# A change to a kernel

A Trainium2 kernel in Tile for eight cores. Each change is traced through the code before it is run; then its result is given, and at the end why.

## The inputs

From the reference program:

~~~python
kernel_name = 'mk_seq_preln_d2_jaxref_r8_c6674a'
~~~

The reference program's inputs, by name, type and shape, before any split over the cores:

~~~text
L0_attn_x: bfloat16 [32, 256, 128]
L0_attn_Wkqv: bfloat16 [16, 128, 264]
L0_attn_bkqv: bfloat16 [16, 264]
L0_attn_Wp: bfloat16 [128, 128]
L0_attn_bp: bfloat16 [128]
L0_ffn_gate_w: bfloat16 [16, 128]
L0_ffn_e_bias: bfloat16 [16]
L0_ffn_gate_proj: bfloat16 [16, 64, 128]
L0_ffn_up_proj: bfloat16 [16, 64, 128]
L0_ffn_down_proj: bfloat16 [16, 128, 64]
L0_ffn_shared_gate_w: bfloat16 [64, 128]
L0_ffn_shared_up_w: bfloat16 [64, 128]
L0_ffn_shared_down_w: bfloat16 [128, 64]
L1_attn_wq: bfloat16 [128, 128]
L1_attn_wk: bfloat16 [128, 128]
L1_attn_wv: bfloat16 [128, 128]
L1_attn_wo: bfloat16 [128, 128]
L1_ffn_w1: bfloat16 [128, 512]
L1_ffn_b1: bfloat16 [512]
L1_ffn_w2: bfloat16 [512, 128]
L1_ffn_b2: bfloat16 [128]
~~~

## The kernel

This version passes the check below.

~~~python
import math
from concourse import mybir
import concourse.bass as bass
dt = mybir.dt
A = mybir.AluOpType
AF = mybir.ActivationFunctionType
AX = mybir.AxisListType
BF = dt.bfloat16
F32 = dt.float32
NB = 4
NT = 2
H = 16
def input_shard_spec():
    return {"L0_attn_x": (("core_a", "core_b", "hbm"), None, None)}
def kernel(tc, ins, outs):
    nc = tc.nc
    V, S, G, T = nc.vector, nc.scalar, nc.gpsimd, nc.tensor
    out = outs[0]
    from contextlib import ExitStack
    with ExitStack() as es:
        es.enter_context(nc.allow_low_precision(reason="bf16 operands"))
        wp = es.enter_context(tc.sbuf_pool(name="w", bufs=1))
        sb = es.enter_context(tc.sbuf_pool(name="sb", bufs=2))
        ps = es.enter_context(tc.psum_pool(name="ps", bufs=1))
        def big(name="big"):
            return ps.tile([128, 1024], F32, name=name, tag="big", bufs=2)
        def qs(name="qs", dtype=F32):
            return ps.tile([128, 512 if dtype == F32 else 1024], dtype, name=name, tag="qs", bufs=2)
        def sm(name="sm", dtype=F32):
            return ps.tile([128, 512 if dtype == F32 else 1024], dtype, name=name, tag="sm", bufs=1)
        def acc(name="acc"):
            return ps.tile([128, 512], F32, name=name, tag="acc", bufs=1)
        nc.scalar.preload_act_table_set("exp_and_others")
        x0 = wp.tile([128, NB, NT, 128], BF, name="x0")
        xin = ins["L0_attn_x"].rearrange("b (t p) d -> p b t d", p=128)
        wkqv = sb.tile([128, H, 264], BF, name="wkqv", tag="hp", bufs=2)
        wsrc = ins["L0_attn_Wkqv"].rearrange("h d e -> d h e")
        nc.sync.dma_start(out=x0[:, 0:2], in_=xin[:, 0:2])
        nc.sync.dma_start(out=wkqv[:, 0:4], in_=wsrc[:, 0:4])
        bq = wp.tile([16, 264], BF, name="bq")
        nc.sync.dma_start(out=bq[:], in_=ins["L0_attn_bkqv"][:, :])
        nc.sync.dma_start(out=wkqv[:, 4:8], in_=wsrc[:, 4:8])
        nc.sync.dma_start(out=x0[:, 2:4], in_=xin[:, 2:4])
        nc.sync.dma_start(out=wkqv[:, 8:12], in_=wsrc[:, 8:12])
        nc.sync.dma_start(out=wkqv[:, 12:16], in_=wsrc[:, 12:16])
        bvr = wp.tile([1, 144], BF, name="bvr")
        G.memset(bvr[:], 0.0)
        nc.sync.dma_start(out=bvr[:, 0:128].rearrange("p (h e) -> p h e", e=8),
                          in_=ins["L0_attn_bkqv"][:, 256:264].unsqueeze(0))
        wpj = wp.tile([128, 128], BF, name="wpj")
        nc.sync.dma_start(out=wpj[:], in_=ins["L0_attn_Wp"][:, :])
        bpr = wp.tile([1, 128], BF, name="bpr")
        nc.sync.dma_start(out=bpr[:], in_=ins["L0_attn_bp"][:].unsqueeze(0))
        gwn = wp.tile([16, 128], BF, name="gwn")
        nc.sync.dma_start(out=gwn[:], in_=ins["L0_ffn_gate_w"][:, :])
        b1n = wp.tile([4, 128], BF, name="b1n")
        nc.sync.dma_start(out=b1n[:], in_=ins["L1_ffn_b1"].rearrange("(c p) -> c p", p=128))
        ebr = wp.tile([128, 16], BF, name="ebr")
        nc.sync.dma_start(out=ebr[:], in_=ins["L0_ffn_e_bias"][:].unsqueeze(0).to_broadcast([128, 16]))
        gpn = sb.tile([128, 8, 128], BF, name="gpn", tag="z2", bufs=3)
        nc.sync.dma_start(out=gpn[:], in_=ins["L0_ffn_gate_proj"].rearrange("(a e) i h -> (e i) a h", e=2))
        upn = sb.tile([128, 8, 128], BF, name="upn", tag="z2", bufs=3)
        nc.sync.dma_start(out=upn[:], in_=ins["L0_ffn_up_proj"].rearrange("(a e) i h -> (e i) a h", e=2))
        dpn = sb.tile([128, 16, 64], BF, name="dpn", tag="z2", bufs=3)
        nc.sync.dma_start(out=dpn[:], in_=ins["L0_ffn_down_proj"].rearrange("e h i -> h e i"))
        sgu = wp.tile([128, 128], BF, name="sgu")
        nc.sync.dma_start(out=sgu[0:64], in_=ins["L0_ffn_shared_gate_w"][:, :])
        nc.sync.dma_start(out=sgu[64:128], in_=ins["L0_ffn_shared_up_w"][:, :])
        sdn = wp.tile([128, 64], BF, name="sdn")
        nc.sync.dma_start(out=sdn[:], in_=ins["L0_ffn_shared_down_w"][:, :])
        wl1 = wp.tile([128, 4, 128], BF, name="wl1")
        for i, n in enumerate(("wq", "wk", "wv", "wo")):
            nc.sync.dma_start(out=wl1[:, i], in_=ins["L1_attn_" + n][:, :])
        w1 = wp.tile([128, 512], BF, name="w1")
        nc.sync.dma_start(out=w1[:], in_=ins["L1_ffn_w1"][:, :])
        w2 = wp.tile([128, 4, 128], BF, name="w2")
        nc.sync.dma_start(out=w2[:], in_=ins["L1_ffn_w2"].rearrange("(c p) d -> p c d", p=128))
        b2r = wp.tile([1, 128], BF, name="b2r")
        nc.sync.dma_start(out=b2r[:], in_=ins["L1_ffn_b2"][:].unsqueeze(0))
        ident = wp.tile([128, 128], BF, name="ident")
        G.memset(ident[:], 1.0)
        G.affine_select(ident[:], ident[:], pattern=[[1, 128]], compare_op=A.is_equal, fill=0.0,
                        base=0, channel_multiplier=-1)
        ones = wp.tile([1, 256], BF, name="ones")
        G.memset(ones[:], 1.0)
        mhalf = wp.tile([128, 2], F32, name="mhalf")
        G.memset(mhalf[:], -0.5)
        epsb = wp.tile([128, 1], F32, name="epsb")
        V.memset(epsb[:], 1e-5)
        warm = wp.tile([128, 512], BF, name="warm")
        V.memset(warm[:], 0.0)
        pwarm = big("pwarm")
        for i in range(9):
            T.matmul(pwarm[:, 0:512], lhsT=warm[:, 0:128], rhs=warm[:])
        lastact = [None]
        fence = {}
        def act_last(i):
            lastact[0] = i
        def after(f, kind):
            if kind not in fence:
                fence[kind] = lastact[0]
            if fence[kind] is None:
                return f()
            with tc.issue_after(fence[kind].ins):
                return f()
        def ln_stats(xt, b0, nb):
            st = sb.tile([128, nb, NT, 6], F32, name="st", bufs=4)
            mv = sb.tile([128, nb, NT, 2], F32, name="mv", bufs=4)
            for b in range(nb):
                for t in range(NT):
                    V.bn_stats(st[:, b, t], xt[:, b0 + b, t])
            for b in range(nb):
                for t in range(NT):
                    V.bn_aggr(mv[:, b, t], st[:, b, t])
            return mv
        def rstd_pool(mv):
            rs = sb.tile([128, NT], F32, name="rs", bufs=4)
            G.tensor_scalar(rs[:], mv[:, 0, :, 1], 1e-5, None, A.add)
            G.tensor_tensor(rs[:], rs[:], mhalf[:], A.pow)
            return rs
        def ln_apply(xt, b, mv, rs, xT, neng, ceng, pt):
            xh = sb.tile([128, NT, 128], BF, name="xh", bufs=3)
            if neng == "act":
                nb_ = sb.tile([128, NT], F32, name="nb_", bufs=3)
                V.scalar_tensor_tensor(nb_[:], mv[:, :, 0], -1.0, rs, A.mult, A.mult)
            for t in range(NT):
                if neng == "act":
                    S.activation(xh[:, t], xt[:, b, t], AF.Identity, bias=nb_[:, t:t + 1], scale=rs[:, t:t + 1])
                else:
                    neng.tensor_scalar(xh[:, t], xt[:, b, t], mv[:, t, 0:1], rs[:, t:t + 1], A.subtract, A.mult)
            for t in range(NT):
                T.transpose(pt[:, 128 * t:128 * t + 128], xh[:, t], ident[:])
            (S.copy if ceng == "act" else V.tensor_copy)(xT[:, 256 * b:256 * b + 256], pt[:, 0:256])
        def layernorm_T(xt, b, xT, neng=None, ceng="dve"):
            mv = ln_stats(xt, b, 1)
            rs = rstd_pool(mv)
            ln_apply(xt, b, mv[:, 0], rs[:], xT, neng or V, ceng, sm("pt", BF))
        x1T = wp.tile([128, 1024], BF, name="x1T")
        for b0 in (0, 2):
            mv = ln_stats(x0, b0, 2)
            rs = sb.tile([128, 2, NT], F32, name="rs0")
            G.tensor_scalar(rs[:], mv[:, :, :, 1], 1e-5, None, A.add)
            powi = G.tensor_tensor(rs[:], rs[:], mhalf[:].unsqueeze(2).to_broadcast([128, 2, NT]), A.pow)
            for b in (b0, b0 + 1):
                ln_apply(x0, b, mv[:, b - b0], rs[:, b - b0], x1T, V, "act", qs("pt0", BF))
        mh = wp.tile([128, H, 128], BF, name="mh")
        qb = wp.tile([128, H], F32, name="qb")
        bqT = wp.tile([128, H], BF, name="bqT")
        pbq = qs("pbq", BF)
        T.transpose(pbq[:, 0:16], bq[:, 128:256], ident[0:16, 0:16])
        V.tensor_copy(bqT[:], pbq[:, 0:16])
        wT = sb.tile([128, H, 2, 128], BF, name="wT", tag="hp", bufs=2)
        def prep_m(g):
            pw = big("pw")
            pwb = pw[:].bitcast(BF)
            for j in range(4):
                for s in range(2):
                    o = (j * 2 + s) * 128
                    T.transpose(pwb[:, o:o + 128], wkqv[:, 4 * g + j, 128 * s:128 * s + 128], ident[:])
            wTg = wT[:, 4 * g:4 * g + 4].rearrange("p a s d -> p (a s d)")
            V.tensor_copy(wTg, pwb[:, 0:1024])
            pm = big("pm")
            for j in range(4):
                h = 4 * g + j
                T.matmul(pm[:, 128 * j:128 * j + 128], lhsT=wT[:, h, 1], rhs=wT[:, h, 0])
            for j in range(4):
                h = 4 * g + j
                T.matmul(pm[:, 512 + j:513 + j], lhsT=wT[:, h, 0], rhs=bqT[:, h:h + 1])
            S.copy(mh[:, 4 * g:4 * g + 4].rearrange("p a d -> p (a d)"), pm[:, 0:512])
            V.tensor_copy(qb[:, 4 * g:4 * g + 4], pm[:, 512:516])
        wv0 = wp.tile([128, 144], BF, name="wv0")
        def prep_v():
            V.tensor_copy(wv0[:, 0:128].rearrange("p (h e) -> p h e", e=8), wkqv[:, :, 256:264])
            V.tensor_copy(wv0[:, 128:144], qb[:])
        ebl = wp.tile([128, NB, NT, H], F32, name="ebl")
        rsum = wp.tile([128, NB * NT], F32, name="rsum")
        va = wp.tile([128, NB, NT, H, 9], BF, name="va")
        lrec = wp.tile([128, NB, NT, H], F32, name="lrec")
        x1 = wp.tile([128, NB, NT, 128], F32, name="x1")
        x2T = wp.tile([128, 1024], BF, name="x2T")
        scale = 1.0 / math.sqrt(128.0)
        def l0_v(b, safe=False):
            pv = qs("pv")
            p3 = pv[:, 0:288].rearrange("p (t c) -> p t c", t=NT)
            for t in range(NT):
                tok = slice(256 * b + 128 * t, 256 * b + 128 * t + 128)
                T.matmul(p3[:, t], lhsT=x1T[:, tok], rhs=wv0[:], start=True, stop=False)
                T.matmul(p3[:, t], lhsT=ones[:, 0:128], rhs=bvr[:], start=False, stop=True)
            pvv = p3[:, :, 0:128].rearrange("p t (h e) -> p t h e", e=8)
            if safe:
                V.tensor_copy(va[:, b, :, :, 0:8], pvv)
                G.memset(va[:, b, :, :, 8:9], 1.0)
            else:
                S.activation(ebl[:, b], p3[:, :, 128:144], AF.Exp, scale=scale)
                V.tensor_tensor(va[:, b, :, :, 0:8], pvv, ebl[:, b].unsqueeze(3).to_broadcast([128, NT, H, 8]), A.mult)
                G.tensor_copy(va[:, b, :, :, 8:9], ebl[:, b].unsqueeze(3))
        qTs = {}
        def l0_q(b, g, safe=False):
            if g == 0:
                qTs[b] = sb.tile([128, H, 256], BF, name="qT", tag="qT", bufs=2)
            qT = qTs[b]
            for k in range(2):
                h0 = 4 * g + 2 * k
                pq = qs("pq")
                for j in range(2):
                    T.matmul(pq[:, 256 * j:256 * j + 256], lhsT=mh[:, h0 + j], rhs=x1T[:, 256 * b:256 * b + 256])
                if safe:
                    V.tensor_tensor(qT[:, h0:h0 + 2], pq[:].rearrange("p (j n) -> p j n", j=2),
                                    qb[:, h0:h0 + 2].unsqueeze(2).to_broadcast([128, 2, 256]), A.add)
                else:
                    (S.copy if g % 2 == 1 and k == 1 else V.tensor_copy)(qT[:, h0:h0 + 2].rearrange("p j n -> p (j n)"), pq[:])
        def l0_attention(b):
            qT = qTs[b]
            p0 = sb.tile([128, H, 256], BF, name="p0", tag="hp", bufs=2)
            p1 = sb.tile([128, H, 128], BF, name="p1", tag="zc", bufs=2)
            po = acc("po")
            def av(hs):
                for h in hs:
                    T.matmul(po[:, 9 * h:9 * h + 9], lhsT=p0[:, h, 0:128], rhs=va[:, b, 0, h], start=(h == 0), stop=False)
                    o = 144 + 9 * h
                    T.matmul(po[:, o:o + 9], lhsT=p0[:, h, 128:256], rhs=va[:, b, 0, h], start=False, stop=False)
                    T.matmul(po[:, o:o + 9], lhsT=p1[:, h], rhs=va[:, b, 1, h], start=False, stop=(h == H - 1))
            for g in range(4):
                pS = big("pS")
                for k in range(2):
                    h0 = 4 * g + 2 * k
                    T.matmul(pS[:, 512 * k:512 * k + 512], lhsT=x1T[:, 256 * b:256 * b + 128], rhs=qT[:, h0:h0 + 2, :])
                act_last(S.activation(p0[:, 4 * g:4 * g + 4].rearrange("p a n -> p (a n)"), pS[:], AF.Exp, scale=scale))
                G.affine_select(p0[:, 4 * g:4 * g + 4, 0:128], p0[:, 4 * g:4 * g + 4, 0:128],
                                pattern=[[0, 4], [1, 128]], compare_op=A.is_ge, fill=0.0, base=0, channel_multiplier=-1)
                if g % 2 == 1:
                    h0 = 4 * (g - 1)
                    pS = big("pS1")
                    for k in range(2):
                        T.matmul(pS[:, 512 * k:512 * k + 512], lhsT=x1T[:, 256 * b + 128:256 * b + 256],
                                 rhs=qT[:, h0 + 4 * k:h0 + 4 * k + 4, 128:256])
                    act_last(S.activation(p1[:, h0:h0 + 8].rearrange("p a n -> p (a n)"), pS[:], AF.Exp, scale=scale))
                    G.affine_select(p1[:, h0:h0 + 8], p1[:, h0:h0 + 8],
                                    pattern=[[0, 8], [1, 128]], compare_op=A.is_ge, fill=0.0, base=0, channel_multiplier=-1)
                if b + 1 < NB:
                    if g == 0:
                        l0_v(b + 1)
                    l0_q(b + 1, g)
                if g == 2:
                    av(range(0, 8))
            av(range(8, 16))
            l0_finish(b, po)
        def l0_finish(b, po):
            po4 = po[:, 0:288].rearrange("p (a e) -> p a e", e=9)
            lr = lrec[:, b].rearrange("p t h -> p (t h)")
            V.reciprocal(lr, po4[:, :, 8])
            sa = sb.tile([128, NT, 128], BF, name="sa")
            V.tensor_tensor(sa[:].rearrange("p t (h e) -> p (t h) e", e=8), po4[:, :, 0:8],
                            lr.unsqueeze(2).to_broadcast([128, 32, 8]), A.mult)
            proj_residual(sa, b, wpj, bpr, x0, x1)
            layernorm_T(x1, b, x2T, V)
        def proj_residual(sa, b, w, brow, xi, xo):
            pt = sm("ptp", BF)
            for t in range(NT):
                T.transpose(pt[:, 128 * t:128 * t + 128], sa[:, t], ident[:])
            saT = sb.tile([128, 256], BF, name="saT")
            V.tensor_copy(saT[:], pt[:, 0:256])
            pp = sm("pp")
            for t in range(NT):
                o = pp[:, 128 * t:128 * t + 128]
                T.matmul(o, lhsT=saT[:, 128 * t:128 * t + 128], rhs=w, start=True, stop=brow is None)
                if brow is not None:
                    T.matmul(o, lhsT=ones[:, 0:128], rhs=brow[:], start=False, stop=True)
            V.tensor_tensor(xo[:, b].rearrange("p t d -> p (t d)"), xi[:, b].rearrange("p t d -> p (t d)"), pp[:, 0:256], A.add)
        tri4 = wp.tile([128, 4, 4], F32, name="tri4")
        V.memset(tri4[:], 0.0)
        for g in range(1, 4):
            V.memset(tri4[:, g, 0:g], 1.0)
        zfill = wp.tile([128, 16], F32, name="zfill")
        for e in range(16):
            V.memset(zfill[:, e:e + 1], -1e-30 * (e + 1))
        selp = wp.tile([16, 8, 2, 64], BF, name="selp")
        with tc.issue_after(powi.ins):
            G.memset(selp[:], 1.0)
        G.affine_select(selp[:].rearrange("p a j i -> p (a j) i"), selp[:].rearrange("p a j i -> p (a j) i"),
                        pattern=[[1, 16], [0, 64]], compare_op=A.is_equal, fill=0.0, base=0, channel_multiplier=-1)
        bdm = wp.tile([128, 4, 9], F32, name="bdm")
        V.memset(bdm[:], 0.0)
        for j in range(4):
            V.memset(bdm[32 * j:32 * j + 32, j, :], 1.0)
        wTt = wp.tile([16, 1024], BF, name="wTt")
        gwT = wp.tile([128, 16], BF, name="gwT")
        def router(c, safe=False):
            NT = 4
            pl = sm("pl")
            for t in range(NT):
                T.matmul(pl[:, 16 * t:16 * t + 16], lhsT=x2T[:, 512 * c + 128 * t:512 * c + 128 * t + 128], rhs=gwT[:])
            sc = sb.tile([128, NT, 16], F32, name="sc")
            f = lambda a: a[:].rearrange("p t e -> p (t e)")
            if safe:
                S.activation(f(sc), pl[:, 0:64], AF.Exp, scale=-1.0)
                V.tensor_scalar(f(sc), f(sc), 1.0, None, A.add)
                V.reciprocal(f(sc), f(sc))
            else:
                S.activation(f(sc), pl[:, 0:64], AF.Tanh, scale=0.5)
                V.tensor_scalar(f(sc), f(sc), 0.5, 0.5, A.mult, A.add)
            ch = sb.tile([128, NT, 16], F32, name="ch")
            V.tensor_tensor(ch[:], sc[:], ebr[:].unsqueeze(1).to_broadcast([128, NT, 16]), A.add)
            c4 = ch[:].rearrange("p t (g j k) -> p (t g) j k", j=2, k=2)
            hi = sb.tile([128, 16, 2], F32, name="hi")
            lo = sb.tile([128, 16, 2], F32, name="lo")
            V.tensor_tensor(hi[:], c4[:, :, :, 0], c4[:, :, :, 1], A.max)
            V.tensor_tensor(lo[:], c4[:, :, :, 0], c4[:, :, :, 1], A.min)
            t1 = sb.tile([128, 3, 16], F32, name="t1")
            V.tensor_tensor(t1[:, 0], hi[:, :, 0], hi[:, :, 1], A.max)
            V.tensor_tensor(t1[:, 1], hi[:, :, 0], hi[:, :, 1], A.min)
            V.tensor_tensor(t1[:, 2], lo[:, :, 0], lo[:, :, 1], A.max)
            V.tensor_tensor(t1[:, 1], t1[:, 1], t1[:, 2], A.max)
            gs = sb.tile([128, NT, 4], F32, name="gs")
            V.tensor_tensor(gs[:].rearrange("p t g -> p (t g)"), t1[:, 0], t1[:, 1], A.add)
            cm = sb.tile([128, NT, 4, 4], F32, name="cm")
            ce = sb.tile([128, NT, 4, 4], F32, name="ce")
            mine = gs[:].unsqueeze(3).to_broadcast([128, NT, 4, 4])
            other = gs[:].unsqueeze(2).to_broadcast([128, NT, 4, 4])
            V.tensor_tensor(cm[:], other, mine, A.is_gt)
            V.tensor_tensor(ce[:], other, mine, A.is_equal)
            V.tensor_tensor(ce[:], ce[:], tri4[:].unsqueeze(1).to_broadcast([128, NT, 4, 4]), A.mult)
            V.tensor_tensor(cm[:], cm[:], ce[:], A.add)
            rk = sb.tile([128, NT, 4], F32, name="rk")
            V.tensor_reduce(rk[:].rearrange("p t g -> p (t g)"), cm[:].rearrange("p t g k -> p (t g) k"), AX.X, A.add)
            gm = sb.tile([128, NT, 4], dt.uint32, name="gm")
            V.tensor_scalar(gm[:], rk[:], 2.0, None, A.is_lt)
            tp = sb.tile([128, NT, 16], F32, name="tp")
            V.tensor_copy(tp[:], zfill[:].unsqueeze(1).to_broadcast([128, NT, 16]))
            gmf = sb.tile([128, NT, 16], dt.uint32, name="gmf")
            V.tensor_copy(gmf[:].rearrange("p t (g k) -> p (t g) k", k=4),
                          gm[:].rearrange("p t g -> p (t g)").unsqueeze(2).to_broadcast([128, 16, 4]))
            V.copy_predicated(f(tp), f(gmf), f(ch))
            m8 = sb.tile([128, NT, 8], F32, name="m8")
            rp = sb.tile([128, NT, 16], F32, name="rp")
            for t in range(NT):
                V.max(m8[:, t], tp[:, t])
            V.tensor_copy(m8[:, :, 4:8], m8[:, :, 0:1].to_broadcast([128, NT, 4]))
            wr = sb.tile([128, NT, 16], F32, name="wr")
            for t in range(NT):
                q8 = sb.tile([128, 16], F32, name="q8", bufs=4)
                V.match_replace(out=q8[:], in_to_replace=m8[:, t], in_values=tp[:, t], imm_value=1e30)
                V.tensor_scalar(rp[:, t], q8[:], 1e29, None, A.is_ge)
            V.tensor_tensor(f(wr), f(sc), f(rp), A.mult)
            sm_ = sb.tile([128, NT], F32, name="sm_")
            V.tensor_reduce(rsum[:, 4 * c:4 * c + 4], wr[:], AX.X, A.add)
            V.tensor_scalar(sm_[:], rsum[:, 4 * c:4 * c + 4], 1e-20, None, A.add)
            V.reciprocal(sm_[:], sm_[:])
            V.tensor_scalar(sm_[:], sm_[:], 2.5, None, A.mult)
            wb = sb.tile([128, NT, 16], BF, name="wb")
            V.tensor_tensor(wb[:], wr[:], sm_[:].unsqueeze(2).to_broadcast([128, NT, 16]), A.mult)
            yield
            pt = sm("ptw", BF)
            for t in range(NT):
                T.transpose(pt[0:16, 128 * t:128 * t + 128], wb[:, t], ident[:])
            S.copy(wTt[:, 512 * c:512 * c + 512], pt[0:16, 0:512])
        guT = wp.tile([128, 2, 8, 128], BF, name="guT")
        sguT = wp.tile([128, 128], BF, name="sguT")
        dT = wp.tile([128, 8, 128], BF, name="dT")
        sdT = wp.tile([64, 128], BF, name="sdT")
        wl1T = wp.tile([128, 4, 128], BF, name="wl1T")
        b1T = wp.tile([128, 4], F32, name="b1T")
        def prep_router():
            pt = sm("ptg", BF)
            T.transpose(pt[:, 0:16], gwn[:], ident[0:16, 0:16])
            T.transpose(pt[:, 16:20], b1n[:], ident[0:4, 0:4])
            V.tensor_copy(gwT[:], pt[:, 0:16])
            V.tensor_copy(b1T[:], pt[:, 16:20])
        def prep_moe():
            for s, src in ((0, gpn), (1, upn)):
                pt = qs("ptm", BF)
                for a in range(8):
                    T.transpose(pt[:, 128 * a:128 * a + 128], src[:, a], ident[:])
                V.tensor_copy(guT[:, s].rearrange("p a d -> p (a d)"), pt[:])
            pt = qs("ptm", BF)
            for a in range(8):
                T.transpose(pt[:, 128 * a:128 * a + 128], dpn[:, 2 * a:2 * a + 2].rearrange("p e i -> p (e i)"), ident[:])
            V.tensor_copy(dT[:].rearrange("p a d -> p (a d)"), pt[:])
            pt = qs("ptm", BF)
            T.transpose(pt[:, 0:128], sgu[:], ident[:])
            T.transpose(pt[0:64, 128:256], sdn[:], ident[:])
            for i in range(4):
                T.transpose(pt[:, 256 + 128 * i:384 + 128 * i], wl1[:, i], ident[:])
            V.tensor_copy(sguT[:], pt[:, 0:128])
            V.tensor_copy(sdT[:], pt[0:64, 128:256])
            V.tensor_copy(wl1T[:].rearrange("p a d -> p (a d)"), pt[:, 256:768])
        x2 = wp.tile([128, NB, NT, 128], F32, name="x2")
        x3T = wp.tile([128, 1024], BF, name="x3T")
        def moe(c, filler=None, mid=None):
            tok = slice(512 * c, 512 * c + 512)
            hT = sb.tile([128, 9, 512], BF, name="hT", tag="hp", bufs=2)
            wbs = sb.tile([128, 8, 512], BF, name="wbs", tag="qT", bufs=2)
            for a in (8, 0, 1, 2, 3, 4, 5, 6, 7):
                pg = big("pg")
                n = 128 if a < 8 else 64
                if a < 8:
                    T.matmul(pg[:, 0:512], lhsT=guT[:, 0, a], rhs=x2T[:, tok])
                    T.matmul(pg[:, 512:1024], lhsT=guT[:, 1, a], rhs=x2T[:, tok])
                else:
                    T.matmul(pg[0:64, 0:512], lhsT=sguT[:, 0:64], rhs=x2T[:, tok])
                    T.matmul(pg[0:64, 512:1024], lhsT=sguT[:, 64:128], rhs=x2T[:, tok])
                sg = sb.tile([128, 512], BF, name="sg", bufs=4)
                act_last(after(lambda: S.activation(sg[0:n], pg[0:n, 0:512], AF.Silu), "silu"))
                if a < 8:
                    pw = qs("pwb")
                    T.matmul(pw[:], lhsT=selp[:, a].rearrange("p j i -> p (j i)"), rhs=wTt[:, tok])
                    S.copy(wbs[:, a], pw[:])
                    h1 = sb.tile([128, 512], BF, name="h1", bufs=4)
                    V.tensor_tensor(h1[:], sg[:], pg[:, 512:1024], A.mult)
                    (G if a % 2 == 0 and a < 7 else V).tensor_tensor(hT[:, a], h1[:], wbs[:, a], A.mult)
                else:
                    V.tensor_tensor(hT[0:64, a], sg[0:64], pg[0:64, 512:1024], A.mult)
                if filler is not None:
                    filler()
            if mid is not None:
                mid()
            for bb in range(2):
                b = 2 * c + bb
                py = acc("py")
                for t in range(NT):
                    o = py[:, 128 * t:128 * t + 128]
                    tt = slice(256 * bb + 128 * t, 256 * bb + 128 * t + 128)
                    T.matmul(o, lhsT=hT[0:64, 8, tt], rhs=sdT[:], start=True, stop=False)
                    for a in range(8):
                        T.matmul(o, lhsT=hT[:, a, tt], rhs=dT[:, a], start=False, stop=(a == 7))
                V.tensor_tensor(x2[:, b].rearrange("p t d -> p (t d)"), x1[:, b].rearrange("p t d -> p (t d)"), py[:, 0:256], A.add)
                layernorm_T(x2, b, x3T, "act", "act")
        call = wp.tile([128, NB, NT, 32], F32, name="call")
        fq = [wp.tile([128, NT, 16, 32], BF, name=f"fq{i}") for i in range(2)]
        fk = [wp.tile([128, NT, 16, 32], BF, name=f"fk{i}") for i in range(2)]
        for i in range(2):
            with tc.issue_after(powi.ins):
                G.memset(fq[i][:, :, :, 15:32], 0.0)
            with tc.issue_after(powi.ins):
                G.memset(fk[i][:, :, :, 15:32], 0.0)
            with tc.issue_after(powi.ins):
                G.memset(fq[i][:, :, :, 14:15], 1.0)
            with tc.issue_after(powi.ins):
                G.memset(fk[i][:, :, :, 14:15], 1.0)
        v9 = wp.tile([128, NB, NT, H, 9], BF, name="v9")
        nv9 = wp.tile([128, NB, NT, H, 9], BF, name="nv9")
        with tc.issue_after(powi.ins):
            G.memset(v9[:, :, :, :, 8:9], 1.0)
        with tc.issue_after(powi.ins):
            G.memset(nv9[:, :, :, :, 8:9], -1.0)
        lrec1 = wp.tile([128, NB, NT, H], F32, name="lrec1")
        fqT = wp.tile([128, NB, 4, 256], BF, name="fqT")
        fkT = wp.tile([128, NB, 4, 256], BF, name="fkT")
        gbd = wp.tile([128, NB, 4, 36], BF, name="gbd")
        x3 = wp.tile([128, NB, NT, 128], F32, name="x3")
        x4T = wp.tile([128, 1024], BF, name="x4T")
        def l1_features_gen(b):
            Fq, Fk = fq[b % 2], fk[b % 2]
            pqkv = big("pqkv")
            p3 = pqkv[:].rearrange("p (t c) -> p t c", t=NT)
            for t in range(NT):
                T.matmul(p3[:, t, 0:384], lhsT=x3T[:, 256 * b + 128 * t:256 * b + 128 * t + 128],
                         rhs=wl1T[:, 0:3].rearrange("p a d -> p (a d)"))
            qkv = sb.tile([128, NT, 384], F32, name="qkv", bufs=2)
            S.copy(qkv[:], p3[:, :, 0:384])
            vv = qkv[:, :, 256:384].rearrange("p t (h e) -> p t h e", e=8)
            G.tensor_copy(v9[:, b, :, :, 0:8], vv)
            G.tensor_scalar(nv9[:, b, :, :, 0:8], vv, -1.0, 0.0, A.mult, A.add)
            sq = sb.tile([128, NT, 32, 8], F32, name="sq", tag="sq", bufs=2)
            S.activation(sq[:].rearrange("p t h e -> p t (h e)"), qkv[:, :, 0:256], AF.Square)
            yield
            n2 = sb.tile([128, NT, 32], F32, name="n2")
            V.tensor_reduce(n2[:].rearrange("p t h -> p (t h)"), sq[:].rearrange("p t h e -> p (t h) e"), AX.X, A.add)
            c = call[:, b]
            V.tensor_scalar(c, n2[:], -1.0, 1.0, A.mult, A.add)
            al = sb.tile([128, NT, 32], F32, name="al")
            V.reciprocal(al[:], c)
            yield
            qh = sb.tile([128, NT, 32, 8], BF, name="qh")
            V.tensor_tensor(qh[:], qkv[:, :, 0:256].rearrange("p t (h e) -> p t h e", e=8),
                            al[:].unsqueeze(3).to_broadcast([128, NT, 32, 8]), A.mult)
            G.tensor_copy(Fq[:, :, :, 0:8], qh[:, :, 0:16])
            G.tensor_scalar(Fk[:, :, :, 0:8], qh[:, :, 16:32], -4.0, 0.0, A.mult, A.add)
            sq2 = sb.tile([128, NT, 32, 8], F32, name="sq2", tag="sq", bufs=2)
            G.tensor_tensor(sq2[:], qh[:], qh[:], A.mult)
            V.tensor_reduce(n2[:].rearrange("p t h -> p (t h)"), sq2[:].rearrange("p t h e -> p (t h) e"), AX.X, A.add)
            yield
            aa = sb.tile([128, NT, 32, 2], F32, name="aa")
            V.tensor_tensor(aa[:, :, 0:16, 0], n2[:, :, 0:16], c[:, :, 0:16], A.mult)
            V.tensor_copy(aa[:, :, 0:16, 1], al[:, :, 0:16])
            V.scalar_tensor_tensor(aa[:, :, 16:32, 1], n2[:, :, 16:32], 2.0, c[:, :, 16:32], A.mult, A.mult)
            V.tensor_scalar(aa[:, :, 16:32, 0], al[:, :, 16:32], 2.0, None, A.mult)
            hb = sb.tile([128, NT, 32, 2], BF, name="hb")
            lb = sb.tile([128, NT, 32, 2], BF, name="lb")
            V.tensor_copy(hb[:], aa[:])
            V.tensor_tensor(lb[:], aa[:], hb[:], A.subtract)
            for k in range(2):
                G.tensor_copy(Fq[:, :, :, 8 + 3 * k:11 + 3 * k:2], hb[:, :, 0:16, k:k + 1].to_broadcast([128, NT, 16, 2]))
                G.tensor_copy(Fk[:, :, :, 8 + 3 * k:10 + 3 * k], hb[:, :, 16:32, k:k + 1].to_broadcast([128, NT, 16, 2]))
            G.tensor_copy(Fq[:, :, :, 9:13:3], lb[:, :, 0:16])
            G.tensor_copy(Fk[:, :, :, 10:14:3], lb[:, :, 16:32])
            for F, FT in ((Fq, fqT), (Fk, fkT)):
                yield
                pt = qs("ptf", BF)
                for g in range(4):
                    for t in range(NT):
                        T.transpose(pt[:, 256 * g + 128 * t:256 * g + 128 * t + 128],
                                    F[:, t, 4 * g:4 * g + 4].rearrange("p h r -> p (h r)"), ident[:])
                (V.tensor_copy if F is Fq else S.copy)(FT[:, b].rearrange("p g n -> p (g n)"), pt[:])
            yield
            pg = qs("pgb")
            for g in range(4):
                for t in range(NT):
                    T.matmul(pg[:, 36 * g:36 * g + 36], lhsT=Fk[:, t, 4 * g:4 * g + 4].rearrange("p h r -> p (h r)"),
                             rhs=v9[:, b, t, 4 * g:4 * g + 4].rearrange("p h e -> p (h e)"), start=(t == 0), stop=(t == 1))
            V.tensor_tensor(gbd[:, b], pg[:, 0:144].rearrange("p (g c) -> p g c", g=4),
                            bdm[:].rearrange("p j e -> p (j e)").unsqueeze(1).to_broadcast([128, 4, 36]), A.mult)
        unit = [0]
        def l1_attention(b, filler):
            po = acc("po1")
            for g in range(4):
                for t in range(NT):
                    T.matmul(po[:, 144 * t + 36 * g:144 * t + 36 * g + 36], lhsT=fqT[:, b, g, 128 * t:128 * t + 128],
                             rhs=gbd[:, b, g], start=(g == 0 and t == 0), stop=False)
            def av(hp, tT):
                for k in range(2):
                    h = 2 * hp + k
                    for t in range(NT):
                        for m in range(NT):
                            T.matmul(po[:, 144 * t + 9 * h:144 * t + 9 * h + 9], lhsT=tT[:, k, m, 128 * t:128 * t + 128],
                                     rhs=nv9[:, b, m, h], start=False, stop=(h == H - 1 and t == 1 and m == 1))
            pend = []
            for hp in range(8):
                pz = big("pz")
                for k in range(2):
                    h = 2 * hp + k
                    g, j = h // 4, h % 4
                    for m in range(NT):
                        T.matmul(pz[:, 512 * k + 256 * m:512 * k + 256 * m + 256],
                                 lhsT=fkT[32 * j:32 * j + 32, b, g, 128 * m:128 * m + 128],
                                 rhs=fqT[32 * j:32 * j + 32, b, g, :])
                tT = sb.tile([128, 2, NT, 256], BF, name="tT", bufs=4)
                tt = tT[:].rearrange("p h m n -> p (h m n)")
                u = unit[0]
                unit[0] += 1
                kind = (2, 0, 2, 0, 2, 0, 2, 1)[u % 8]
                if kind == 0:
                    z2 = sb.tile([128, 1024], F32, name="z2", tag="z2", bufs=3)
                    S.activation(z2[:], pz[:], AF.Square)
                    after(lambda: S.activation(tt, z2[:], AF.Sqrt, bias=neg1[:]), "sqrt")
                elif kind == 1:
                    u_ = sb.tile([128, 1024], BF, name="u_", bufs=2)
                    V.tensor_scalar(u_[:], pz[:], -1.0, 0.0, A.add, A.max)
                    y_ = sb.tile([128, 1024], BF, name="y_", bufs=2)
                    V.tensor_scalar(y_[:], u_[:], 2.0, None, A.add)
                    z2 = sb.tile([128, 1024], BF, name="z2", tag="z2", bufs=3)
                    V.tensor_tensor(z2[:], y_[:], u_[:], A.mult)
                    after(lambda: S.activation(tt, z2[:], AF.Sqrt, bias=tiny[:]), "sqrt")
                else:
                    zc = sb.tile([128, 1024], F32, name="zc", tag="zc", bufs=2)
                    V.tensor_scalar(zc[:], pz[:], 1.0, None, A.max)
                    z2 = sb.tile([128, 1024], F32, name="z2", tag="z2", bufs=3)
                    G.tensor_tensor(z2[:], zc[:], zc[:], A.mult)
                    after(lambda: S.activation(tt, z2[:], AF.Sqrt, bias=neg1[:]), "sqrt")
                pend.append((hp, tT))
                if len(pend) > 2:
                    av(*pend.pop(0))
                filler()
            for p in pend:
                av(*p)
            return l1_norm(b, po)
        def l1_norm(b, po):
            po4 = po[:, 0:288].rearrange("p (a e) -> p a e", e=9)
            lr = lrec1[:, b].rearrange("p t h -> p (t h)")
            V.reciprocal(lr, po4[:, :, 8])
            sa = sb.tile([128, NT, 128], BF, name="sa")
            V.tensor_tensor(sa[:].rearrange("p t (h e) -> p (t h) e", e=8), po4[:, :, 0:8],
                            lr.unsqueeze(2).to_broadcast([128, 32, 8]), A.mult)
            return sa
        def l1_post_gen(b, sa, dst):
            proj_residual(sa, b, wl1T[:, 3], None, x2, x3)
            yield
            layernorm_T(x3, b, x4T, "act", "act")
            yield
            yield from ffn_gen(b, dst)
        neg1 = wp.tile([128, 1], F32, name="neg1")
        V.memset(neg1[:], -1.0 + 1e-6)
        tiny = wp.tile([128, 1], F32, name="tiny")
        V.memset(tiny[:], 1e-6)
        YW = NT * 128 + 1
        yo = wp.tile([128, NB, YW], BF, name="yo")
        with tc.issue_after(powi.ins):
            G.memset(yo[:, :, YW - 1:YW], 0.0)
        every = wp.tile([128, NB, 8, YW], BF, name="every")
        def ffn_gen(b, dst):
            tb = slice(256 * b, 256 * b + 256)
            rT = sb.tile([128, 4, 256], BF, name="rT")
            ph2 = [qs("ph"), qs("ph")]
            for c in range(4):
                T.matmul(ph2[c // 2][:, 256 * (c % 2):256 * (c % 2) + 256], lhsT=w1[:, 128 * c:128 * c + 128], rhs=x4T[:, tb])
            for c in range(4):
                if c % 2:
                    S.activation(rT[:, c], ph2[c // 2][:, 256 * (c % 2):256 * (c % 2) + 256], AF.Relu, bias=b1T[:, c:c + 1])
                else:
                    V.tensor_scalar(rT[:, c], ph2[c // 2][:, 256 * (c % 2):256 * (c % 2) + 256], b1T[:, c:c + 1], 0.0, A.add, A.max)
            yield
            py = qs("py2")
            for t in range(NT):
                o = py[:, 128 * t:128 * t + 128]
                for c in range(4):
                    T.matmul(o, lhsT=rT[:, c, 128 * t:128 * t + 128], rhs=w2[:, c], start=(c == 0), stop=False)
                T.matmul(o, lhsT=ones[:, 0:128], rhs=b2r[:], start=False, stop=True)
            V.tensor_tensor(dst[:, b, 0:256], x3[:, b].rearrange("p t d -> p (t d)"), py[:, 0:256], A.add)
        onesq = wp.tile([128, 128], BF, name="onesq")
        with tc.issue_after(powi.ins):
            G.memset(onesq[:], 1.0)
        bad = wp.tile([128, 1], dt.int32, name="bad")
        def guard():
            okm = sb.tile([128, 1032], BF, name="okm", tag="sq", bufs=2)
            o = 0
            for src, n, tests in ((lrec[:].rearrange("p b t h -> p (b t h)"), 128, ((1e-20, A.is_ge), (1e20, A.is_le))),
                                  (ebl[:].rearrange("p b t h -> p (b t h)"), 128, ((1e-8, A.is_ge), (1e8, A.is_le))),
                                  (call[:].rearrange("p b t h -> p (b t h)"), 256, ((-1.0, A.is_le), (-1e6, A.is_ge))),
                                  (rsum[:], 8, ((1e-3, A.is_ge),))):
                for v, op in tests:
                    G.tensor_scalar(okm[:, o:o + n], src, v, 1.0, op, A.mult)
                    o += n
            pk = qs("pk")
            for i in range(3):
                T.matmul(pk[:, 0:344], lhsT=onesq[:], rhs=okm[:, 344 * i:344 * i + 344], start=(i == 0), stop=(i == 2))
            cnt = sb.tile([128, 1], F32, name="cnt")
            V.tensor_reduce(cnt[:], pk[:, 0:344], AX.X, A.add)
            V.tensor_scalar(yo[:, 1, YW - 1:YW], cnt[:], 128.0 * 1032.0 - 0.5, None, A.is_lt)
        def l0_safe(b):
            l0_v(b, True)
            for g in range(4):
                l0_q(b, g, True)
            qT = qTs[b]
            po = acc("po")
            for t in range(NT):
                for h in range(H):
                    pS = qs("pSs")
                    T.matmul(pS[:, 0:256], lhsT=qT[:, h, 128 * t:128 * t + 128], rhs=x1T[:, 256 * b:256 * b + 256])
                    s_ = sb.tile([128, 256], F32, name="s_", tag="sq", bufs=2)
                    S.copy(s_[:], pS[:, 0:256])
                    G.affine_select(s_[:], s_[:], pattern=[[-1, 256]], compare_op=A.is_ge, fill=-3e38,
                                    base=128 * t, channel_multiplier=1)
                    nm = sb.tile([128, 1], F32, name="nm")
                    V.tensor_reduce(nm[:], s_[:], AX.X, A.max)
                    V.tensor_scalar(nm[:], nm[:], -scale, None, A.mult)
                    pr = sb.tile([128, 256], BF, name="pr", tag="saT")
                    S.activation(pr[:], s_[:], AF.Exp, scale=scale, bias=nm[:])
                    av_rows(po, t, h, pr, va[:, b])
            l0_finish(b, po)
        def av_rows(po, t, h, pr, v):
            pt = sm("pts", BF)
            for m in range(NT):
                T.transpose(pt[:, 128 * m:128 * m + 128], pr[:, 128 * m:128 * m + 128], ident[:])
            pT = sb.tile([128, 256], BF, name="pT", tag="sa")
            V.tensor_copy(pT[:], pt[:, 0:256])
            o = 144 * t + 9 * h
            for m in range(NT):
                T.matmul(po[:, o:o + 9], lhsT=pT[:, 128 * m:128 * m + 128], rhs=v[:, m, h],
                         start=(t == 0 and h == 0 and m == 0), stop=(t == 1 and h == H - 1 and m == 1))
        def l1_safe(b, identf, selc):
            pqkv = big("pqkv")
            p3 = pqkv[:].rearrange("p (t c) -> p t c", t=NT)
            for t in range(NT):
                T.matmul(p3[:, t, 0:384], lhsT=x3T[:, 256 * b + 128 * t:256 * b + 128 * t + 128],
                         rhs=wl1T[:, 0:3].rearrange("p a d -> p (a d)"))
            V.tensor_copy(v9[:, b, :, :, 0:8], p3[:, :, 256:384].rearrange("p t (h e) -> p t h e", e=8))
            n2 = sb.tile([128, NT, 32], F32, name="n2")
            c = sb.tile([128, NT, 32], F32, name="al")
            FT = []
            for k in range(2):
                F = sb.tile([128, NT, 16, 32], F32, name="Fs", tag="zc", bufs=2)
                V.memset(F[:].rearrange("p t h r -> p (t h r)"), 0.0)
                qk = p3[:, :, 128 * k:128 * k + 128].rearrange("p t (h e) -> p t h e", e=8)
                sq = sb.tile([128, NT, 16, 8], F32, name="sqs", tag="sq", bufs=2)
                V.tensor_copy(F[:, :, :, 0:8], qk)
                V.tensor_tensor(sq[:], F[:, :, :, 0:8], F[:, :, :, 0:8], A.mult)
                n_ = n2[:, :, 16 * k:16 * k + 16]
                for t in range(NT):
                    V.tensor_reduce(n2[:, t, 16 * k:16 * k + 16], sq[:, t], AX.X, A.add)
                V.tensor_scalar(c[:, :, 16 * k:16 * k + 16], n_, -1.0, 1.0, A.mult, A.add)
                V.memset(F[:, :, :, 8 + (1 - k):9 + (1 - k)], 1.0)
                V.tensor_copy(F[:, :, :, 8 + k:9 + k], n_.unsqueeze(3))
                if k == 1:
                    V.tensor_scalar(F[:, :, :, 0:8], F[:, :, :, 0:8], -2.0, None, A.mult)
                    V.tensor_copy(F[:, :, :, 10:11], c[:, :, 16:32].unsqueeze(3))
                fT = sb.tile([128, 4, 256], F32, name="fTs", tag="z2", bufs=3)
                for g in range(4):
                    pt = sm("ptf")
                    for t in range(NT):
                        T.transpose(pt[:, 128 * t:128 * t + 128], F[:, t, 4 * g:4 * g + 4].rearrange("p h r -> p (h r)"), identf)
                    S.copy(fT[:, g], pt[:, 0:256])
                FT.append(fT)
            fqs, fks = FT
            po = acc("po1")
            for t in range(NT):
                for h in range(H):
                    g, j = h // 4, h % 4
                    r = slice(32 * j, 32 * j + 32)
                    pz = qs("pzs")
                    T.matmul(pz[:, 0:256], lhsT=fqs[r, g, 128 * t:128 * t + 128], rhs=fks[r, g])
                    T.matmul(pz[:, 256:512], lhsT=selc[r], rhs=fks[r, g])
                    ds = sb.tile([128, 256], F32, name="ds", tag="sg", bufs=4)
                    V.tensor_scalar(ds[:], pz[:, 256:512], c[:, t, h:h + 1], 1e-6, A.mult, A.max)
                    V.reciprocal(ds[:], ds[:])
                    rs = sb.tile([128, 256], F32, name="rss", tag="h1", bufs=4)
                    V.tensor_tensor(ds[:], ds[:], pz[:, 0:256], A.mult)
                    V.tensor_scalar(ds[:], ds[:], 0.0, None, A.max)
                    S.activation(rs[:], ds[:], AF.Sqrt)
                    V.tensor_scalar(ds[:], ds[:], 1.0, None, A.add)
                    S.activation(ds[:], ds[:], AF.Sqrt)
                    V.tensor_tensor(rs[:], rs[:], ds[:], A.add)
                    nm = sb.tile([128, 1], F32, name="nm")
                    V.tensor_reduce(nm[:], rs[:], AX.X, A.min)
                    V.reciprocal(rs[:], rs[:])
                    V.tensor_scalar(rs[:], rs[:], nm[:], None, A.mult)
                    pr = sb.tile([128, 256], BF, name="pr", tag="saT")
                    V.tensor_tensor(pr[:], rs[:], rs[:], A.mult)
                    av_rows(po, t, h, pr, v9[:, b])
            return l1_norm(b, po)
        def fallback():
            identf = sb.tile([128, 128], F32, name="identf", tag="qh")
            V.tensor_copy(identf[:], ident[:])
            selc = sb.tile([128, 128], F32, name="selc", tag="qh")
            G.memset(selc[:], 0.0)
            for j in range(4):
                G.affine_select(selc[:], selc[:], pattern=[[0, 128]], compare_op=A.not_equal, fill=1.0,
                                base=-(32 * j + 10), channel_multiplier=1)
            for b in range(NB):
                l0_safe(b)
            for c in range(2):
                drain([router(c, True)])
                moe(c)
            for b in range(NB):
                sa = l1_safe(b, identf[:], selc)
                drain([l1_post_gen(b, sa, yo)])
        fgen = {b: l1_features_gen(b) for b in range(NB)}
        def step(gens):
            def run():
                while gens:
                    try:
                        next(gens[0])
                        return
                    except StopIteration:
                        gens.pop(0)
            return run
        def drain(gens):
            for g in gens:
                for _ in g:
                    pass
        for g in range(4):
            prep_m(g)
            l0_q(0, g)
        prep_v()
        l0_v(0)
        prep_router()
        r = [router(0), router(1)]
        for b in range(NB):
            l0_attention(b)
            if b == 0:
                prep_moe()
            if b == 1:
                next(r[0])
            if b == 2:
                drain([r[0]])
        next(r[1])
        moe(0, mid=lambda: drain([r[1]]))
        gens = [fgen[0], fgen[1]]
        moe(1, step(gens))
        drain(gens)
        od = out.rearrange("(r b) (t p) d -> p b r t d", b=NB, p=128)
        def send(cc, b):
            cc.remote_dma_broadcast_einops(every[:, b], yo[:, b], remote_sem=cc.sems[b], repeat="R p f -> S p R f")
        def receive(cc, b):
            cc.wait_inc(cc.sems[b], 16, acquire=[every[:, b]])
            for t in range(NT):
                nc.sync.dma_start(out=od[:, b, :, t], in_=every[:, b, :, 128 * t:128 * t + 128])
        with tc.collective(replica_groups=[list(range(8))], shared_outs=[every[:]], sems=NB) as cc:
            post = []
            for b in range(NB):
                gens = post + ([fgen[2], fgen[3]] if b == 0 else [])
                sa = l1_attention(b, step(gens))
                drain(gens)
                post = [l1_post_gen(b, sa, yo)]
                if b == 0:
                    guard()
                else:
                    send(cc, b - 1)
            drain(post)
            send(cc, NB - 1)
            receive(cc, 0)
            receive(cc, 1)
            V.tensor_reduce(bad[:], every[:, 1, :, YW - 1], AX.X, A.max)
            flag = nc.values_load(bad[0:1, 0:1], min_val=0, max_val=1)
            receive(cc, 2)
            receive(cc, 3)
        with tc.If(flag > 0):
            fence.update(silu=None, sqrt=None)
            fallback()
            with tc.collective(replica_groups=[list(range(8))], shared_outs=[every[:]], sems=NB) as cc:
                for b in range(NB):
                    send(cc, b)
                for b in range(NB):
                    receive(cc, b)
~~~

## The check

Each version is built for the chip and then run in the instruction-level simulator with its race detector on. The run must end, and the outputs must be finite and agree with the reference within bounds. A version can fail by a data race, a semaphore race, a deadlock, NaN or inf, wrong values, a read of memory that it has not written, or a refusal by the build. The simulator fills memory that was never written with NaN and refuses most reads of bytes that still belong to an earlier tile. Tile gives a tile its slot at its first write; tiles of one tag take their slots in the order in which the code first writes them, while other ready work may be reordered; a deadlock over slots is found when the kernel is built.

## Change 1, to the kernel above

~~~diff
--- before.py
+++ after.py
@@ -115,7 +115,7 @@
             return mv
         def rstd_pool(mv):
             rs = sb.tile([128, NT], F32, name="rs", bufs=4)
-            G.tensor_scalar(rs[:], mv[:, 0, :, 1], 1e-5, None, A.add)
+            V.tensor_scalar(rs[:], mv[:, 0, :, 1], 1e-5, None, A.add)
             G.tensor_tensor(rs[:], rs[:], mhalf[:], A.pow)
             return rs
         def ln_apply(xt, b, mv, rs, xT, neng, ceng, pt):
@@ -139,7 +139,7 @@
         for b0 in (0, 2):
             mv = ln_stats(x0, b0, 2)
             rs = sb.tile([128, 2, NT], F32, name="rs0")
-            G.tensor_scalar(rs[:], mv[:, :, :, 1], 1e-5, None, A.add)
+            V.tensor_scalar(rs[:], mv[:, :, :, 1], 1e-5, None, A.add)
             powi = G.tensor_tensor(rs[:], rs[:], mhalf[:].unsqueeze(2).to_broadcast([128, 2, NT]), A.pow)
             for b in (b0, b0 + 1):
                 ln_apply(x0, b, mv[:, b - b0], rs[:, b - b0], x1T, V, "act", qs("pt0", BF))
@@ -209,7 +209,7 @@
                                     qb[:, h0:h0 + 2].unsqueeze(2).to_broadcast([128, 2, 256]), A.add)
                 else:
                     (S.copy if g % 2 == 1 and k == 1 else V.tensor_copy)(qT[:, h0:h0 + 2].rearrange("p j n -> p (j n)"), pq[:])
-        def l0_attention(b):
+        def l0_attention(b, hook=None):
             qT = qTs[b]
             p0 = sb.tile([128, H, 256], BF, name="p0", tag="hp", bufs=2)
             p1 = sb.tile([128, H, 128], BF, name="p1", tag="zc", bufs=2)
@@ -237,8 +237,10 @@
                     act_last(S.activation(p1[:, h0:h0 + 8].rearrange("p a n -> p (a n)"), pS[:], AF.Exp, scale=scale))
                     G.affine_select(p1[:, h0:h0 + 8], p1[:, h0:h0 + 8],
                                     pattern=[[0, 8], [1, 128]], compare_op=A.is_ge, fill=0.0, base=0, channel_multiplier=-1)
+                if hook is not None:
+                    hook(g)
                 if b + 1 < NB:
-                    if g == 0:
+                    if g == 2:
                         l0_v(b + 1)
                     l0_q(b + 1, g)
                 if g == 2:
@@ -618,7 +620,7 @@
                                   (call[:].rearrange("p b t h -> p (b t h)"), 256, ((-1.0, A.is_le), (-1e6, A.is_ge))),
                                   (rsum[:], 8, ((1e-3, A.is_ge),))):
                 for v, op in tests:
-                    G.tensor_scalar(okm[:, o:o + n], src, v, 1.0, op, A.mult)
+                    V.tensor_scalar(okm[:, o:o + n], src, v, 1.0, op, A.mult)
                     o += n
             pk = qs("pk")
             for i in range(3):
@@ -747,15 +749,20 @@
             for g in gens:
                 for _ in g:
                     pass
-        for g in range(4):
+        def hook0(g):
+            if g < 2:
+                prep_m(g + 2)
+                l0_q(0, g + 2)
+            if g == 1:
+                prep_v()
+                l0_v(0)
+                prep_router()
+        for g in range(2):
             prep_m(g)
             l0_q(0, g)
-        prep_v()
-        l0_v(0)
-        prep_router()
         r = [router(0), router(1)]
         for b in range(NB):
-            l0_attention(b)
+            l0_attention(b, hook0 if b == 0 else None)
             if b == 0:
                 prep_moe()
             if b == 1:
~~~

### Trace

1. The diff, hunk by hunk.
 - `rstd_pool`: the `+ 1e-5` step moves from G to V; it reads `mv[:, 0, :, 1]` and writes `rs`, in SBUF.
 - The `rs0` block: the same move; `powi` stays on G.
 - `l0_attention(b, hook=None)`: a new argument.
 - `hook(g)` is called after the `p1` part of each group, and `l0_v(b + 1)` moves from g == 0 to g == 2. This touches tags `big`, `qs`, `sm`, `va` and `wv0`.
 - `guard`: seven `tensor_scalar` writes to `okm` move from G to V.
 - Main sequence: before attention only `prep_m(0)`, `l0_q(0,0)`, `prep_m(1)`, `l0_q(0,1)` remain. `hook0` issues `prep_m(2)`, `l0_q(0,2)` at g = 0, and `prep_m(3)`, `l0_q(0,3)`, `prep_v`, `l0_v(0)`, `prep_router` at g = 1. This moves reads of `wkqv` and `wT` (tag `hp`) and tiles of tag `big`.

2. Engine moves in `rstd_pool` and `rs0`. Operands are SBUF F32 with `[128, NT]` or `[128, 2, NT]` shapes; one source and an immediate are legal for VectorE. The write by V and the read by `G.tensor_tensor(..., A.pow)` go through the tile `rs`, so Tile orders them. The value is the same `var + 1e-5`. These close.

3. `guard`. Widths are 128+128+128+128+256+256+8 = 1032, the width of `okm`, so every column is written before the `pk` matmuls at 344×3. The operands are SBUF. The tile edges order V before TensorE. Closed.

4. Values under the new order: is each thing written before it is read?
 - g = 0 reads `qT` heads 0–3, from `l0_q(0,0)`. The hook then writes `mh` and `qb` 8–11 and `qT` 8–11. `l0_q(1,0)` reads `mh` 0–3.
 - g = 1 reads `qT` 4–7; its `p1` part reads heads 0–7. The hook then writes `mh`, `qb` and `qT` 12–15. `prep_v` therefore comes after all of `qb`, and `l0_v(0)` after `wv0`.
 - g = 2 reads `qT` 8–11 and runs `l0_v(1)`, then `av(range(0, 8))` reads `va[:, 0]`, written at g = 1.
 - g = 3 reads `qT` 12–15.
 - For later b, `va[:, b+1]` is written at g = 2 of batch b, before batch b+1 reads it.
 - `gwT` is written at g = 1 of batch 0, and the router generator starts only at b == 1.
 So dataflow by name is sound.

5. Slots of tag `hp`, two of them. The first tile is `wkqv = sb.tile([128, H, 264], BF, name="wkqv", tag="hp", bufs=2)`, filled by DMA. The second is `wT`, first written by `V.tensor_copy(wTg, pwb[:, 0:1024])` in `prep_m(0)`. The third is `p0 = sb.tile([128, H, 256], BF, name="p0", tag="hp", bufs=2)`, first written by the Exp activation at g = 0 of `l0_attention(0)`. It needs a slot that `wkqv` or `wT` has given up.

6. When do those two give up their slots? A release depends on every accessor of the tile. The last reads of `wT` are the `pm` matmuls of `prep_m(3)`. The last read of `wkqv` is in `prep_v`, `wkqv[:, :, 256:264]`, after the transposes of `prep_m(3)`. In the old code all of them precede `p0`. Now `prep_m(3)` and `prep_v` stand at the g = 1 hook, after the first write of `p0` in the code. Question: can the scheduler run them ahead of that write, since nothing reads `p0` in them?

7. They need tag `big`, two slots, written first in code order. From g = 0 that order is:
 - `pS` (g = 0)
 - `pw`, `pm` of `prep_m(2)`
 - `pS` (g = 1)
 - `pS1` (g = 1)
 - `pw`, `pm` of `prep_m(3)`

 `pS` (g = 0) takes a slot; its matmuls need only `x1T` and `qT` 0–3. Its reader is the Exp activation into `p0[:, 0:4]`, which waits for an `hp` slot, so this `big` slot stays held.

8. `pw` of `prep_m(2)` can take the other `big` slot: transposes, then `V.tensor_copy` into `wT`, which still has its slot. It is freed, `pm` takes it, `S.copy` and `V.tensor_copy` read it, and it is freed too. `l0_q(0,2)` uses tag `qs`. So even on the kindest schedule `prep_m(2)` gets through with one slot, and the first trip of the hook does not stop the kernel.

9. Next in the tag is `pS` (g = 1), which takes that second slot. Its reader is the Exp into `p0[:, 4:8]`, which also needs `p0` to have a slot. Now both `big` slots are held by score tiles whose only readers write `p0`.

10. `pS1` must come next, then `pw` of `prep_m(3)`. `pS1` finds no free slot, and `pw` comes after it in the tag. The transposes of `prep_m(3)` therefore cannot start. Hence `wT` keeps its last readers outstanding and so does `wkqv`; `prep_v` also needs `qb` 12–15 from `prep_m(3)`.

11. The cycle is thus: Exp into `p0` ← slot `hp` ← release of `wT` or `wkqv` ← `prep_m(3)` ← slot `big` ← release of `pS` ← Exp into `p0`. Could another freed tile break it? The earlier `big` tiles (`pwarm`, `pw` and `pm` of groups 0 and 1) are finished and give only the two slots already counted. Tag `hp` has no other tile before `p0`. `p1` is of tag `zc` and does not help. Reordering other ready work cannot move `pw` of `prep_m(3)` before `pS` and `pS1`.

12. Remaining place: the `qT` tag holds `qTs[0]` and `qTs[1]` in two slots, with `wbs` much later, so no new hold arises. `prep_router` uses `sm` and closes its tile by two V copies.

13. Weighing. The engine moves and the order of values close. The slot cycle between `hp` and `big` is certain on every schedule, and no instruction runs before the build meets it. The forecast is a deadlock over slots, found at build.

Verdict before the run: it deadlocks (chance of passing: 3 in 100).

### Result

The version deadlocked.

~~~text
concourse.bass_interp.DeadlockException: Deadlock detected!
Tile p0_372 (needed by I-378, InstActivation from kernel.py::228) is waiting for a slot of tag 'hp' of pool 'sb' (bufs=2); all of that tag's slots are held by wT_231, wkqv_105.
Tile pS1_423 (needed by I-424, InstMatmult from kernel.py::235) is waiting for a slot of tag 'big' of pool 'ps' (bufs=2); all of that tag's slots are held by pS_375, pS_418.
If the tiles on a line above must be live at the same time, raise bufs= for their tag or give some of them another tag.
Core 0, ins I-379, InstTensorScalarAffineSelect from kernel.py::229 deadlocked waiting for instruction I-378, InstActivation from kernel.py::228 to complete in instruction I-379
Core 0, ins I-422, InstTensorScalarAffineSelect from kernel.py::229 deadlocked waiting for instruction I-421, InstActivation from kernel.py::228 to complete in instruction I-422
Core 0, ins I-425, InstMatmult from kernel.py::235 deadlocked waiting for instruction I-424, InstMatmult from kernel.py::235 to start in instruction I-425
Core 0, ins I-426, InstActivation from kernel.py::237 deadlocked waiting for instruction I-425, InstMatmult from kernel.py::235 to complete in instruction I-426
Core 0, ins I-426, InstActivation from kernel.py::237 deadlocked waiting for instruction I-424, InstMatmult from kernel.py::235 to complete in instruction I-426
Core 0, ins I-427, InstTensorScalarAffineSelect from kernel.py::238 deadlocked waiting for instruction I-426, InstActivation from kernel.py::237 to complete in instruction I-427
Core 0, ins I-429, InstMatmult from kernel.py::159 deadlocked waiting for instruction I-424, InstMatmult from kernel.py::235 to start in instruction I-429
Core 0, ins I-430, InstMatmult from kernel.py::159 deadlocked waiting for instruction I-429, InstMatmult from kernel.py::159 to start in instruction I-430
[cut]
~~~

## Trying a fix

Step 11 found this cycle: p0_372 waits for an hp slot held by wT_231 and wkqv_105, while pS1_423 waits behind pS_375 and pS_418 in big. The repair must leave p0 an hp slot; group-sized wT tiles in the idle tT slots do so without more SBUF.

~~~diff
--- before.py
+++ after.py
@@ -150,6 +150,6 @@
         T.transpose(pbq[:, 0:16], bq[:, 128:256], ident[0:16, 0:16])
         V.tensor_copy(bqT[:], pbq[:, 0:16])
-        wT = sb.tile([128, H, 2, 128], BF, name="wT", tag="hp", bufs=2)
         def prep_m(g):
+            wT = sb.tile([128, 4, 2, 128], BF, name="wT", tag="tT", bufs=4)
             pw = big("pw")
             pwb = pw[:].bitcast(BF)
@@ -158,13 +158,13 @@
                     o = (j * 2 + s) * 128
                     T.transpose(pwb[:, o:o + 128], wkqv[:, 4 * g + j, 128 * s:128 * s + 128], ident[:])
-            wTg = wT[:, 4 * g:4 * g + 4].rearrange("p a s d -> p (a s d)")
+            wTg = wT[:].rearrange("p a s d -> p (a s d)")
             V.tensor_copy(wTg, pwb[:, 0:1024])
             pm = big("pm")
             for j in range(4):
                 h = 4 * g + j
-                T.matmul(pm[:, 128 * j:128 * j + 128], lhsT=wT[:, h, 1], rhs=wT[:, h, 0])
+                T.matmul(pm[:, 128 * j:128 * j + 128], lhsT=wT[:, j, 1], rhs=wT[:, j, 0])
             for j in range(4):
                 h = 4 * g + j
-                T.matmul(pm[:, 512 + j:513 + j], lhsT=wT[:, h, 0], rhs=bqT[:, h:h + 1])
+                T.matmul(pm[:, 512 + j:513 + j], lhsT=wT[:, j, 0], rhs=bqT[:, h:h + 1])
             S.copy(mh[:, 4 * g:4 * g + 4].rearrange("p a d -> p (a d)"), pm[:, 0:512])
             V.tensor_copy(qb[:, 4 * g:4 * g + 4], pm[:, 512:516])
~~~

Each wT is used only inside its prep_m call and holds 2048 bytes per partition, exactly a tT slot; four groups fit its four slots, long before l1_attention. Batch 0's p0 then takes the second hp slot, and wkqv is released at the g = 1 hook before batch 1 needs one. No tag grows. The remaining risk is a fault in the moved work that the deadlock hid. Chance of passing: 90 in 100.

The patched version passed the check.

The run confirms that the slot cycle is gone and that the moved work passes the check; the patched version was not run on a chip. The patch cures the fault and gives up no part of change 1: the hook still issues groups 2 and 3. The two slots of tag `rT`, 2048 bytes each and first used in `ffn_gen`, are another possible place for the group tiles, which was not run. The engine moves were not tested alone.

## Why change 1 failed

The deciding rule is given with the check: tiles of one tag are first written in code order, so a tile cannot pass an earlier one that finds no slot. If a holder is released only by code that needs a slot behind that tile, and the tile itself waits in the end for that release, neither ever comes: here `pS1` waits for the readers of the two `pS` tiles, these wait for `p0`, and `p0` waits for `prep_m(3)`, whose `pw` stands behind `pS1`. In the first kernel the loop over `prep_m(g)` and `prep_v()` ended before `l0_attention`, so both `hp` holders had their last readers ahead of `p0`.

On a chip. The build stops while the instructions are being ordered, so no program exists and nothing reaches a chip.

The trace in hindsight. The forecast was right, and by the reported cause. Steps 5 to 11 decided it, and they hold. The message also agrees with step 8's account that `prep_m(2)` gets through on one `big` slot, since the second slot ends with the `pS` of g = 1. Step 12 is incomplete. It says "the `qT` tag holds `qTs[0]` and `qTs[1]` in two slots, with `wbs` much later"; `l0_q` makes a `qT` tile for each of the four batches, so `qTs[2]` and `qTs[3]` come before `wbs`. The conclusion there does not suffer, because the patched version passes with the same `qT` tiles.

To carry over. When work is moved behind the first writes of other tiles, list for each tag the tiles first written before the moved code and ask whether any holder is released only by that moved code. Such a holder is harmless while the moved code does not depend on the waiting tile, directly or through other work, and can still get its own slots, as `wkqv` is in the patched version; it deadlocks when those slots stand behind a tile that waits, directly or through other tags, for that holder. Do it for all the tags together, since here neither `hp` nor `big` alone closes the cycle.
